# A change to a kernel

A Trainium2 kernel in raw Bass. Each change is traced through the code before it is run; then its result is given, and at the end why.

## The inputs

From the reference program:

~~~python
kernel_name = 'mk_macaron_d2_jaxref_r8_cc1d8a'
~~~

The reference program's inputs, by name, type and shape:

~~~text
L0_attn_in_features: float32 [8, 512, 128]
L0_attn_W_q: float32 [128, 128]
L0_attn_W_k: float32 [128, 128]
L0_attn_W_v: float32 [128, 128]
L0_attn_W_o: float32 [128, 128]
L0_ffn_router_w: float32 [128, 8]
L0_ffn_router_b: float32 [8]
L0_ffn_W1: float32 [8, 128, 512]
L0_ffn_b1: float32 [8, 512]
L0_ffn_W2: float32 [8, 512, 128]
L0_ffn_b2: float32 [8, 128]
L1_attn_rms_mix_w: float32 [128]
L1_attn_rms_ffn_w: float32 [128]
L1_attn_Wg: float32 [128, 128]
L1_attn_bg: float32 [128]
L1_attn_Wv: float32 [128, 128]
L1_attn_bv: float32 [128]
L1_attn_Wd: float32 [128, 128]
L1_attn_bd: float32 [128]
L1_attn_W_gate: float32 [384, 128]
L1_attn_W_up: float32 [384, 128]
L1_attn_W_out: float32 [128, 384]
L1_ffn_weight: float32 [128, 128]
L1_ffn_bias: float32 [128]
~~~

## The kernel

This version passes the check below. Parts that the changes do not touch are left out, as marked.

~~~python
from contextlib import ExitStack
import numpy as np
import concourse.bass as bass
from concourse import mybir
F32 = mybir.dt.float32
F32R = mybir.dt.float32r
BF16 = mybir.dt.bfloat16
U32 = mybir.dt.uint32
ALU = mybir.AluOpType
ACT = mybir.ActivationFunctionType
AX = mybir.AxisListType
NB = 8
S = 512
D = 128
NE = 8
NC = 4
NH = 16
NF = 3
HH = 4
NG = NH // HH
SB = 128
ORDER = [(1, (0, 1)), (1, (2, 3, 4)), (1, (5, 6, 7)), (2, (0, 1)), (2, (2, 3, 4)), (2, (5, 6, 7))]
PHASES = len(ORDER)
USES = [(m, b) for m, batches in ORDER for b in batches]
# ... lines 25 to 28 left out
        self.tiles, self.blocks = self.units * S // 128, (2 * self.units * S + NE * (SB - 1)) // SB
# ... lines 30 to 33 left out
PHASE = []
# ... lines 35 to 37 left out
OF_TILE = [f for f in range(PHASES) for _ in range(PHASE[f].tiles)]
OF_BLOCK = [f for f in range(PHASES) for _ in range(PHASE[f].blocks)]
NBLK, NTILE = len(OF_BLOCK), len(OF_TILE)
TILES, KB = max(p.tiles for p in PHASE), max(p.blocks for p in PHASE)
# ... lines 42 to 44 left out
FIRST_FILL = pieces_of(0, 0, PHASE[0].blocks * SB)
LATER_FILL = pieces_of(0, PHASE[0].blocks * SB, SLOTS) + pieces_of(1, 0, SLOTS)
PAIRS = [(p.block + k, min(2, p.blocks - k)) for p in PHASE for k in range(0, p.blocks, 2)]
# ... lines 48 to 64 stand in the diff
QR = 3
NEG = -1.0e38
MAGIC = 1.5 * 2.0 ** 23
# ... lines 68 to 74 stand in the diff
    "split": ("G1.35 S0.5+4", [], 1),
    "wquant": ("D0.85 D1.4 D1.3 P0.34 A0.25", [(3, 4)], 1),
    "prep": ("D1.3 G1.1 D0.15 A1.6 P0.57 A0.5 P0.8 D1.4 A0.2 D1.2", [(4, 5), (6, 7)], 2),
    "route": ("P0.23 D4.8", [(0, 1)], 1),
    "scat": ("G2.55+2.5", [], 1),
# ... lines 80 to 86 stand in the diff
           [(4, 5), (6, 7), (8, 9), (16, 17), (18, 19), (26, 27)], 1),
    "stack": ("S1.8+3.5", [], 1),
    "maxi": ("P0.6 D0.68 D0.68", [(0, 1, 2)], 1),
    "mrow": ("D1.2 P0.3 A0.58 S1.8+2.4", [(1, 2)], 1),
# ... lines 91 to 98 stand in the diff
              "A0.66<32,33 D0.72 P1<22 D0.72<36,39 P2.6 G1.4<16 D0.68<38,39",
              [(6, 7), (8, 9), (10, 11), (12, 13), (15, 16), (21, 22), (23, 25), (26, 27), (28, 30), (31, 32), (33, 35), (36, 37), (38, 40)], TAILS),
}
# ... lines 102 to 105 left out
def last_block(f):
    return PHASE[f].block + PHASE[f].blocks - 1
def follows(stage, u, k):
    if stage in ("first", "sload"):
# ... lines 110 to 120 left out
    if stage == "route":
        if k == 0:
            return [("prep", PHASE[u].unit + j, 9) for j in range(PHASE[u].units)] + [("first", 0, 1)]
        return [("comb", last_tile(u - 2), 1)] if u >= 2 else []
# ... lines 125 to 139 stand in the diff
        if k == 3:
            return [("proj", u - 1, 24)]
# ... lines 142 to 163 left out
    if stage == "mxb":
        return [("gated", u, 40)] if k == 0 else []
# ... lines 166 to 172 stand in the diff
    for stage, (text, holds, lanes) in STAGES.items():
        steps = []
        for k, item in enumerate(text.split()):
            item, _, after = item.partition("<")
            share, _, late = item[1:].partition("+")
            steps.append((item[0], float(share), float(late or 0.12), [int(x) for x in after.split(",")] if after else [k - 1]))
        plan[stage] = (steps, {x[0]: len(x) - 1 for x in holds}, {b: (x[0], i) for x in holds for i, b in enumerate(x[1:])})
        for u in range(counts[stage]):
            for k, step in enumerate(steps):
                lane = TAIL_LANE[u] if stage in ("mxa", "gated", "mxb") else u % lanes
                queues.setdefault((stage, lane, step[0]), []).append((u, k))
    before, after = {}, {}
    for (stage, _, _), queue in queues.items():
        for at, (u, k) in enumerate(queue):
# ... lines 187 to 192 left out
    while todo:
        x, seen = todo.pop()
        if seen:
            _, share, late, _ = plan[x[0]][0][x[2]]
# ... lines 197 to 201 left out
    done, free, bank_free, bank_of, rows = {}, dict.fromkeys("SPDAG", 0.0), dict.fromkeys(POOL_BANKS, 0.0), {}, []
    heads = dict.fromkeys(queues, 0)
    known = {}
    while heads:
        best = None
        for key, at in heads.items():
            stage, _, engine = key
# ... lines 209 to 221 left out
        start, _, key, u, k = best
        stage, _, engine = key
        steps, holds, ends = plan[stage]
        free[engine] = start + steps[k][1]
        done[stage, u, k] = free[engine] + steps[k][2]
# ... lines 227 to 238 left out
class Flow:
# ... lines 240 to 242 left out
    def place(self, u, name):
        if self.lane_of:
            lane = self.lane_of[u]
            return lane, self.lane_of[:u].count(lane) * len(self.steps) + self.steps[name]
        lane = u % len(self.sems)
        return lane, u // len(self.sems) * len(self.steps) + self.steps[name]
    def step(self, u, name):
        lane, n = self.place(u, name)
        assert self.count[lane] == n, (name, u, self.count, n)
        self.count[lane] += 1
        return self.sems[lane], 1
    def at(self, u, name):
        lane, n = self.place(u, name)
        return self.sems[lane], n + 1
class Waits:
    def __init__(self, e):
        self.e, self.seen = e, {}
    def wait_ge(self, sem, n):
        if self.seen.get(id(sem), 0) < n:
            self.e.wait_ge(sem, n)
            self.seen[id(sem)] = n
def build(nc, a, out):
    ctx = ExitStack()
    with ctx:
        def sb(name, shape, dt=F32):
            return ctx.enter_context(nc.sbuf_tensor(name, shape, dt))
        def sem(name):
            return ctx.enter_context(nc.semaphore(name))
        def flow(name, steps, lanes=1, lane_of=None):
            return Flow([sem(f"{name}_{i}") for i in range(lanes)], steps, lane_of)
# ... lines 273 to 287 stand in the diff
        P = sb("P", [128, PR, S])
        Va = [sb(f"Va{i}", [128, 4, NH, 16]) for i in range(2)]
        ob, hd = sb("ob", [128, S]), sb("hd", [128, 4, 128])
# ... lines 291 to 298 stand in the diff
        wqk = sb("wqk", [D, 4, D])
        wv = sb("wv", [D, D])
# ... lines 301 to 303 left out
        wga, wup = sb("wga", [D, 384]), sb("wup", [D, 384])
        wout = sb("wout", [128, NF, D])
# ... lines 306 to 319 stand in the diff
        gate = sb("gate", [128, NB, 2, 4])
        rt = sb("rt", [128, 5, 8 * TILES])
# ... lines 322 to 325 left out
        sm_a, sm_m = sb("sm_a", [128, 44]), sb("sm_m", [128, 104])
        sm_p, sm_f = [sb(f"sm_p{i}", [128, 144]) for i in range(2)], [sb(f"sm_f{i}", [128, 112]) for i in range(TAILS)]
# ... lines 328 to 341 stand in the diff
        s_y = [sem(f"s_y{n}") for n in range(YW)]
        l_yg = [sem(f"l_yg{n}") for n in range(YR)]
        s_qk = [sem("s_qk0"), sem("s_qk1")]
        l_stack = [sem(f"l_stack{n}") for n in range(QR)]
# ... lines 346 to 352 stand in the diff
        d_prep = flow("d_prep", "bn agg eps nm max dd ix fx den rec g1 g2 o1 o2 c", 2)
        p_prep = flow("p_prep", "rs", 2)
        t_route = flow("t_route", "n")
# ... lines 356 to 362 stand in the diff
        d_proj = flow("d_proj", "bn agg eps nm qc qs qr q2 kc ks kr k2 v")
        p_proj = flow("p_proj", "rs q k")
# ... lines 365 to 380 left out
        def flat(ap):
            return ap.rearrange("p j c -> p (j c)")
        def blocks(ap):
            return ap.rearrange("p (j c) -> p j c", c=128)
        def shared(stage, u, k, i=0):
            return bank[bank_of[stage, u, k][i]][:, :]
        def follow(engine, stages):
            live = {}
            for _, stage, u, k, by in rows:
                if by == engine:
                    if (stage, u) not in live:
                        live[stage, u] = stages[stage](u)
                    next(live[stage, u])
            assert all(next(part, None) is None for part in live.values())
# ... lines 395 to 413 left out
        def slots_written(w, f):
            w.wait_ge(s_slot[f % 2], 32 * sum(PHASE[g].tiles for g in range(f % 2, f + 1, 2)))
        def last_row(n):
# ... lines 417 to 424 stand in the diff
                e.dma_start(xs[:, 0, :, :], a["x"][0]).then_inc(l_x[0], 16)
                e.dma_start(small[:, 0:SMALL], a["small"]).then_inc(l_first, 16)
                e.dma_start(ident[:, :], a["ident"]).then_inc(l_first, 16)
                e.dma_start(rw0[:, :], a["rwt"]).then_inc(l_first, 16)
                e.dma_start(rwr[:, :], a["rwr"]).then_inc(l_first, 16)
# ... lines 430 to 436 stand in the diff
                    e.dma_start(zd[f][i:i + n].rearrange("(p j) d -> p j d", p=128), zeros[:, 0:n // 128, :]).then_inc(done, 16)
            def later():
# ... lines 439 to 448 left out
            def sload(n):
                e.dma_start(P[:, n, :], a["w1"][n]).then_inc(l_raw[n], 16)
# ... lines 451 to 462 stand in the diff
            def zin(n):
                f, (u, width) = OF_PAIR[n], PAIRS[n]
# ... lines 465 to 469 left out
                e.dma_start(zin_b[n % ZP][:, 0:width, :], zd[f % 2][k:k + SB * width].rearrange("(j p) d -> p j d", p=128)
                            ).then_inc(l_zin[n % ZP], 16)
# ... lines 472 to 482 stand in the diff
                k = u - PHASE[f].block
# ... lines 484 to 492 stand in the diff
            def proj(b):
                par = b % 2
# ... lines 495 to 503 left out
            def stack(n):
                b, g = divmod(n, NG)
                q_, k_ = Qs[n % QR], Ks[n % QR]
                w.wait_ge(s_qk[b % 2], QK * (b // 2 + 1))
                w.wait_ge(*d_init.at(0, "keys"))
                if n >= QR:
                    w.wait_ge(*t_sc.at(5 * (n - QR) + 4, "s"))
                for s_ in range(2):
                    for dst, src in ((k_, kd), (q_, qd)):
                        e.dma_start(dst[64 * s_:64 * s_ + ROWS, :, :],
                                    src[b % 2, HH * g + s_:HH * g + HH:2].rearrange("p r t -> r p t")
                                    ).then_inc(l_stack[n % QR], 16)
                yield
            def mrow(n):
# ... lines 518 to 524 left out
            def mxb(b):
                w.wait_ge(*d_mx[1].at(b, "x"))
# ... lines 527 to 534 stand in the diff
            w = Waits(e)
            freed, row = {}, {}
            def mm(o, lhs, rhs, start, stop, **kw):
                return e.matmul(o, lhs, rhs, start=start, stop=stop, **kw)
            def take(stage, u, k, *readers):
                for bk, reader in zip(bank_of[stage, u, k], readers, strict=True):
                    if bk in freed:
                        w.wait_ge(*freed[bk])
                    freed[bk] = reader
                return bank[bk][:, :]
# ... lines 545 to 548 left out
            def prep(q):
                z, lane = zb[:, q % ZR, :, :], q % 2
                w.wait_ge(l_first, 64)
                w.wait_ge(*a_prep.at(q, "z"))
                w.wait_ge(*p_init.at(0, "zero"))
# ... lines 554 to 558 left out
                for j in range(4):
                    t = mm(o[:, 8 * j:8 * j + 8], pb[lane][:, j * 128:(j + 1) * 128], rwt[:, :], j == 0, j == 3,
                           skip_group_check=True)
                t.then_inc(*t_prep.step(q, "logits"))
                yield
            def route(f):
# ... lines 565 to 571 left out
                mm(o[:, 8 * T:16 * T], ones[:, :], c, False, True, skip_group_check=True).then_inc(*t_route.step(f, "n"))
                yield
            def zin(n):
                o = take("zin", n, 1, a_zin.at(n, "z"))
                w.wait_ge(l_zin[n % ZP], 16 * (n // ZP + 1))
                turn(o, zin_b[n % ZP][:, 0:PAIRS[n][1], :]).then_inc(*t_zin.step(n, "z"))
                yield
            def hid(u):
# ... lines 580 to 582 left out
                w.wait_ge(l_wt[u % WR], 16 * (u // WR + 1))
# ... lines 584 to 586 left out
                t.then_inc(*t_hid.step(u, "h"))
                f = OF_BLOCK[u]
                k = u - PHASE[f].block
# ... lines 590 to 605 stand in the diff
                turn(take("proj", b, 4, a_proj.at(b, "zt")), blocks(ab[0][:, :])).then_inc(*t_proj.step(b, "z"))
                yield
                w.wait_ge(l_att, 64)
                for i, (k, name, reader) in enumerate(((6, "q0", "qc"), (8, "q1", "qs"), (16, "k0", "kc"), (18, "k1", "ks"))):
                    o = take("proj", b, k, d_proj.at(b, reader))
                    w.wait_ge(*a_proj.at(b, "zt"))
                    mm(o, wqk[:, i, :], z, True, True).then_inc(*t_proj.step(b, name))
                    yield
                o = take("proj", b, 26, d_proj.at(b, "v"))
                for j in range(4):
                    t = mm(o[:, j * 128:(j + 1) * 128], z[:, j * 128:(j + 1) * 128], wv[:, :], j == 0, j == 3,
                           skip_group_check=True)
# ... lines 618 to 621 left out
            def maxi(i):
# ... lines 623 to 626 left out
                def scores(a_, qb, col, start):
                    for s_ in range(2):
                        o, h, width, at = shared("maxi", i, 0, s_), 2 * a_ + s_, 128 * (qb + 1), (64 * s_, 0)
                        lhs, rhs = pair(Qs, h, n, slice(qb * 128, (qb + 1) * 128), ROWS), pair(Ks, h, n, slice(0, width), ROWS)
                        mm(o[:, col:col + width], lhs, rhs, start, False, skip_group_check=True, tile_position=at)
                def diags(*cols):
                    for s_ in range(2):
                        for col in cols:
                            t = mm(shared("maxi", i, 0, s_)[:, col:col + 128], identb[:, :], mask[:, :], False, True,
                                   skip_group_check=True)
# ... lines 637 to 651 left out
            def mrow(n):
# ... lines 653 to 710 left out
            def heads(b):
# ... lines 712 to 717 left out
                for j in range(4):
                    t = mm(o[:, j * 128:(j + 1) * 128], ob[:, j * 128:(j + 1) * 128], wo[:, :], j == 0, j == 3,
                           skip_group_check=True)
                t.then_inc(*t_head.step(b, "o"))
                yield
            def wquant(_):
                o = take("wquant", 0, 3, a_wq.at(0, "w"))
                w.wait_ge(*d_wq.at(0, "o"))
                e.transpose(o[:, 0:128], tb[0][0][:, 0, :], ident[:, :]).then_inc(*t_wq.step(0, "w"))
                yield
            def mx(v):
                def run(b):
                    t_, name = lane_t[TAIL_LANE[b]], ("mxa", "mxb")[v]
                    o = take(name, b, 9, a_mx[v].at(b, "zt"))
                    w.wait_ge(*p_mx[v].at(b, "o"))
# ... lines 733 to 740 stand in the diff
                        t = mm(o[:, j * 128:(j + 1) * 128], t_[1][:, j, :], wdT[:, :], False, j == 3, skip_group_check=True)
                    t.then_inc(*t_mx[v].step(b, "o"))
                    yield
                return run
            def gated(b):
# ... lines 746 to 752 left out
                for i, name in enumerate("gvd"):
                    o = take("gated", b, 8 + 2 * i, a_ga.at(b, name))
                    w.wait_ge(*a_ga.at(b, "xn"))
                    mm(o, wg3[:, i, :], xn, True, True).then_inc(*t_ga.step(b, name))
# ... lines 757 to 785 left out
        def vector_program(e):
            w = Waits(e)
            def begin():
                e.memset(mhalf, -0.5)
                e.memset(one8, 1.0)
                e.memset(rt[:, 0, :], 0.0).then_inc(*d_init.step(0, "half"))
            def first(_):
                w.wait_ge(l_first, 64)
                e.tensor_scalar(hb3, b3, 0.5, None, ALU.mult)
                e.tensor_copy(identb[:, :], ident[:, :]).then_inc(*d_init.step(0, "identb"))
                e.tensor_tensor(rwt[:, :], rw0[:, :], rwr[:, :], ALU.subtract).then_inc(*d_init.step(0, "rw"))
                yield
                e.memset(ones[:, :], 1.0).then_inc(*d_init.step(0, "ones"))
                w.wait_ge(l_const, 48)
# ... lines 800 to 808 stand in the diff
                for j in range(4):
                    t = e.bn_stats(st[:, j, :], src[:, j, :])
# ... lines 811 to 815 left out
            def shift(sm_, f, u):
                _, mv, ve, _, _ = stat_views(sm_)
                w.wait_ge(*f.at(u, "agg"))
                e.tensor_scalar(ve, mv[:, :, 1], 1e-5, None, ALU.add).then_inc(*f.step(u, "eps"))
            def minus(sm_, f, p, u):
                _, mv, _, rs_, nm = stat_views(sm_)
# ... lines 822 to 824 left out
            def prep(q):
# ... lines 826 to 866 left out
                e.tensor_tensor(o1[:, tiles, :], io, fx[:, :, 0:1].to_broadcast([128, 4, 8]), ALU.is_equal).then_inc(*f.step(q, "o1"))
                e.tensor_tensor(o2[:, tiles, :], io, fx[:, :, 1:2].to_broadcast([128, 4, 8]), ALU.is_equal).then_inc(*f.step(q, "o2"))
                w.wait_ge(*f.at(q, "o2"))
                e.tensor_tensor(cb[:, tiles, :], o1[:, tiles, :], o2[:, tiles, :], ALU.add).then_inc(*f.step(q, "c"))
                yield
            def route(f):
                g, o, T = d_route, shared("route", f, 0), PHASE[f].tiles
# ... lines 874 to 881 left out
                    w.wait_ge(*g.at(f, name))
                w.wait_ge(*t_route.at(f, "n"))
# ... lines 884 to 890 stand in the diff
                then(e.tensor_tensor_scan(inc, go_on, tot, 0.0, ALU.mult, ALU.add), "i")
                then(e.tensor_tensor(c4, by_e(inc)[:, :, T - 1:T].to_broadcast([128, 8, EB]),
# ... lines 893 to 898 left out
                then(e.tensor_tensor(by_e(base), by_e(base), by_e(tot), ALU.subtract), "b2")
# ... lines 900 to 904 left out
                then(e.tensor_tensor(rk[:, :, :], ends.unsqueeze(1).to_broadcast([128, KB, 8]),
                                     kth.unsqueeze(2).to_broadcast([128, KB, 8]), ALU.is_le), "k")
# ... lines 907 to 919 stand in the diff
                x, g = xs[:, b, j, :], gate[:, b, :, j:j + 1]
                w.wait_ge(l_yg[t % YR], 32 * (t // YR + 1))
                w.wait_ge(*d_prep.at(q, "c"))
                x_ready(w, q)
                e.scalar_tensor_tensor(out=x, in0=yg[t % YR][:, 0, :], scalar=g[:, 0, :], in1=x, op0=ALU.mult, op1=ALU.add
                                       ).then_inc(*d_comb.step(t, "y1"))
                w.wait_ge(*d_comb.at(t, "y1"))
# ... lines 927 to 929 left out
            def proj(b):
# ... lines 931 to 951 left out
                    e.tensor_tensor(ta, shared("proj", b, (6, 16)[i]), rot[:, 0, :], ALU.mult).then_inc(*f.step(b, c + "c"))
# ... lines 953 to 955 left out
                    e.tensor_tensor(zt, shared("proj", b, (8, 18)[i]), rot[:, 1, :], ALU.mult).then_inc(*f.step(b, c + "s"))
# ... lines 957 to 967 left out
                e.tensor_copy(Va[par][:, :, :, 0:8], shared("proj", b, 26).rearrange("p (j h d) -> p j h d", j=4, h=NH)
                              ).then_inc(*f.step(b, "v"))
# ... lines 970 to 979 left out
            def mrow(n):
# ... lines 981 to 1020 left out
            def scaled(f, u_, src, sm_, n):
                am, sc, rcp = sm_[:, 64:64 + n], sm_[:, 80:80 + n], sm_[:, 96:96 + n]
                e.tensor_reduce(am, src, AX.X, ALU.max, apply_absolute_value=True).then_inc(*f.step(u_, "am"))
                w.wait_ge(*f.at(u_, "am"))
                e.tensor_scalar(sc, am, 1.0 / 7.5, 1e-30, ALU.mult, ALU.max).then_inc(*f.step(u_, "sc"))
                w.wait_ge(*f.at(u_, "sc"))
                e.reciprocal(rcp, sc).then_inc(*f.step(u_, "rc"))
            def nearest(f, u_, u, r, t):
# ... lines 1029 to 1032 left out
                e.scalar_tensor_tensor(out=t, in0=r, scalar=MAGIC / 8, in1=u, op0=ALU.mult, op1=ALU.add).then_inc(*f.step(u_, "r1"))
# ... lines 1034 to 1037 left out
                e.scalar_tensor_tensor(out=u, in0=r, scalar=-0.125, in1=u, op0=ALU.mult, op1=ALU.add).then_inc(*f.step(u_, "r3"))
                w.wait_ge(*f.at(u_, "r3"))
                e.scalar_tensor_tensor(out=t, in0=t, scalar=1.0, in1=u, op0=ALU.mult, op1=ALU.min).then_inc(*f.step(u_, "mn"))
                w.wait_ge(*f.at(u_, "mn"))
# ... lines 1042 to 1048 stand in the diff
                w.wait_ge(*f.at(0, "rc"))
                e.tensor_tensor(g3(u), g3(src), sm_[:, 96:100].unsqueeze(2).to_broadcast([128, 4, 32]), ALU.mult
                                ).then_inc(*f.step(0, "u"))
# ... lines 1052 to 1080 left out
                    e.scalar_tensor_tensor(out=x, in0=blocks(shared(("mxa", "mxb")[v], b, 11)), scalar=0.5, in1=x, op0=ALU.mult,
                                           op1=ALU.add).then_inc(*f.step(b, "x"))
                    yield
                return run
            def gated(b):
                f, sm_, T, x = d_ga, sm_f[TAIL_LANE[b]], lane_t[TAIL_LANE[b]], xs[:, b, :, :]
                _, mv, ve, rs_, _ = stat_views(sm_)
# ... lines 1088 to 1114 left out
                e.tensor_scalar(t_, t_, 1.0 / D, 1e-6, ALU.mult, ALU.add).then_inc(*f.step(b, "t6"))
                yield
                for c in range(NF):
# ... lines 1118 to 1120 left out
                    e.scalar_tensor_tensor(out=flat(T[3]), in0=flat(T[3]), scalar=1.0, in1=shared("gated", b, 23 + 5 * c),
                                           op0=ALU.add, op1=ALU.mult).then_inc(*f.step(b, f"m{c}"))
# ... lines 1123 to 1127 left out
                    e.scalar_tensor_tensor(out=flat(h), in0=flat(T[3]), scalar=0.5, in1=shared("gated", b, 26 + 5 * c),
                                           op0=ALU.mult, op1=ALU.mult).then_inc(*f.step(b, f"h{c}"))
                    yield
                w.wait_ge(*t_ga.at(b, "o"))
                w.wait_ge(*p_ga.at(b, "x"))
# ... lines 1133 to 1139 stand in the diff
            w = Waits(e)
            def norm(dst, src, sm_, n=D):
                _, _, _, rs_, nm = stat_views(sm_)
# ... lines 1143 to 1145 left out
            def prep(q):
                f, sm_, lane, b = a_prep, sm_p[q % 2], q % 2, USES[q][1]
# ... lines 1148 to 1151 left out
                norm(zb[:, q % ZR, :, :], xs[:, b, :, :], sm_, D - 1).then_inc(*f.step(q, "z"))
# ... lines 1153 to 1156 left out
                e.activation(pb[lane][:, :], shared("prep", q, 4), ACT.Copy).then_inc(*f.step(q, "zt"))
# ... lines 1158 to 1161 left out
            def zin(n):
                w.wait_ge(*t_zin.at(n, "z"))
                if n >= ZH:
                    w.wait_ge(*t_hid.at(sum(PAIRS[n - ZH]) - 1, "h"))
                width = PAIRS[n][1]
# ... lines 1167 to 1176 stand in the diff
                w.wait_ge(*d_comb.at(4 * UNIT[1, b] + 3, "y2"))
                w.wait_ge(*d_proj.at(b, "nm"))
                if b:
                    w.wait_ge(*d_proj.at(b - 1, "k2"))
                norm(blocks(ab[0][:, :]), xs[:, b, :, :], sm_a).then_inc(*a_proj.step(b, "z"))
# ... lines 1182 to 1185 left out
                e.activation(ab[1][:, :], shared("proj", b, 4), ACT.Copy).then_inc(*a_proj.step(b, "zt"))
                yield
                for i, c in enumerate("qk"):
# ... lines 1189 to 1191 left out
                    e.activation(part[i][0][:, :], ab[2][:, :], ACT.Copy).then_inc(*a_proj.step(b, c + "0"))
                    yield
                    w.wait_ge(*d_proj.at(b, c + "r"))
                    e.activation(part[i][1][:, :], ab[0][:, :], ACT.Copy).then_inc(*a_proj.step(b, c + "1"))
                    yield
            def mrow(n):
# ... lines 1198 to 1247 left out
            def gated(b):
# ... lines 1249 to 1271 left out
                e.activation(flat(T[4]), shared("gated", b, 12), ACT.Tanh, bias=hb3[:, 2:3], scale=0.5).then_inc(*f.step(b, "d"))
# ... lines 1273 to 1284 left out
                e.activation(flat(T[2]), shared("gated", b, 21), ACT.Copy, scale=ffnw).then_inc(*f.step(b, "zf"))
                yield
                for c in range(NF):
                    w.wait_ge(*t_ga.at(b, f"g{c}"))
                    if c:
# ... lines 1290 to 1296 stand in the diff
            def root(sm_):
                _, _, ve, rs_, _ = stat_views(sm_)
                return e.tensor_tensor(rs_, ve, mhalf, ALU.pow)
            def prep(q):
# ... lines 1301 to 1303 left out
            def split(n):
                w.wait_ge(l_raw[n], 32)
                e.tensor_tensor(P[:, n, :], P[:, n, :], last_row(n), ALU.subtract).then_inc(*p_split.step(n, "w"))
# ... lines 1307 to 1315 left out
                yield
            def comb(t):
# ... lines 1318 to 1324 stand in the diff
                    e.indirect_dma_start(yg[t % YR][:, k, :], None, yd[f % 2][0:SB * PHASE[f].blocks],
                                         bass.IndirectOffsetOnAxis(ap=pos[:, f % 2, k, i:i + 1], axis=0)).then_inc(l_yg[t % YR], 16)
                yield
            def proj(b):
# ... lines 1329 to 1331 left out
                for c in "qk":
                    w.wait_ge(*d_proj.at(b, c + "s"))
                    e.tensor_tensor(ab[2][:, :], ab[2][:, :], ab[0][:, :], ALU.add).then_inc(*p_proj.step(b, c))
# ... lines 1335 to 1392 left out
        def _(e):
            sync_program(e)
        @block.tensor
        def _(e):
            tensor_program(e)
        @block.vector
        def _(e):
            vector_program(e)
        @block.scalar
        def _(e):
            scalar_program(e)
        @block.gpsimd
        def _(e):
            gpsimd_program(e)
def constants():
# ... lines 1408 to 1417 left out
    ident = np.eye(128, dtype=np.float32)
    q, k = np.arange(128)[:, None], np.arange(128)[None, :]
    mask = np.where(k > q, np.float32(NEG), np.float32(0.0)).astype(np.float32)
    tri = (q < k).astype(np.float32)
    return rot, ident, mask, tri
def kernel(**inputs):
# ... lines 1424 to 1427 left out
    rot, ident, mask, tri = constants()
    swap = np.arange(128) ^ 1
    Wq, Wk = g["L0_attn_W_q"], g["L0_attn_W_k"]
    small = np.zeros((128, SMALL), np.float32)
# ... lines 1432 to 1434 left out
    small[:, 89] = g["L1_attn_bv"]
    small[:, 90] = g["L1_attn_bd"]
# ... lines 1437 to 1451 stand in the diff
        "wv": g["L0_attn_W_v"].T,
        "wo": g["L0_attn_W_o"].T,
        "rwt": in_last(g["L0_ffn_router_w"], g["L0_ffn_router_b"]),
        "rwr": spread(g["L0_ffn_router_w"]),
# ... lines 1456 to 1462 stand in the diff
        "wout": g["L1_attn_W_out"].T.reshape(NF, 128, D).transpose(1, 0, 2),
        "wt": g["L1_ffn_weight"],
# ... lines 1465 to 1474 left out
~~~

## The check

Each version is built for the chip and then run in the instruction-level simulator with its race detector on. The run must end, and the outputs must be finite and agree with the reference within bounds. A version can fail by a data race, a semaphore race, a deadlock, NaN or inf, wrong values, a read of memory that it has not written, or a refusal by the build. The simulator fills memory that was never written with NaN and refuses most reads of bytes that still belong to an earlier tile.

## Change 1, to the kernel above

~~~diff
--- before.py
+++ after.py
@@ -48,17 +48,17 @@
 OF_PAIR = [OF_BLOCK[u] for u, _ in PAIRS]
 PAIR = {u + j: (n, j) for n, (u, w) in enumerate(PAIRS) for j in range(w)}
 EB = -(-TILES * 128 // SB)
-SMALL = 256 + 8 * TILES
+SMALL = 128 + 8 * TILES
+BIAS = (NE + 1) * 128
 ZR = 5
 ZP = 3
 ZH = 3
 HB = 4
-YW = 4
+YW = 3
 TAIL_LANE = (0, 1, 0, 2, 3, 1, 0, 2)
 TAILS = max(TAIL_LANE) + 1
 def lane_before(b):
     return max([p for p in range(b) if TAIL_LANE[p] == TAIL_LANE[b]], default=-1)
-WROW = 512 + 128
 WR = 5
 PR = 10
 YR = 5
@@ -68,7 +68,7 @@
 SCALE = 8.0 ** -0.5
 QPART, KPART = (0, 0, 1, 1, 0, 2), (0, 1, 0, 1, 2, 0)
 ROWS = 8 * len(QPART)
-POOL_BANKS = (0, 1, 3, 4, 6, 7)
+POOL_BANKS = (0, 1, 2, 3, 4, 6, 7)
 STAGES = {
     "first": ("D0.8 D1.7", [], 1),
     "sload": ("S0.95+6", [], 1),
@@ -80,7 +80,8 @@
     "wload": ("S1.3+4", [], 1),
     "zin": ("S0.5+2.7 P0.25 A0.38", [(1, 2)], 1),
     "hid": ("P0.92 A0.62", [(0, 1)], 1),
-    "res": ("P0.92 D0.32 S0.5+3.2", [], 1),
+    "bias": ("D1.2 D1.2 D1.2 D1.2", [], 1),
+    "res": ("P0.97 P0.97 A0.4 S0.5+3.2", [(0, 2)], 1),
     "comb": ("G2.5+2.5 D0.75", [], 1),
     "proj": ("D1.4 G1.1 D0.15 A1.6 P0.57 A0.55 P1 D0.68 P1<5 D0.68 G1.27 A0.6 D0.68 A0.6 D0.68 S2.6+4 P1<5 D0.68 P1<5 D0.68 G1.27 "
            "A0.6 D0.68 A0.6 D0.68 S2.6+4 P1.1<5 D0.68",
@@ -91,8 +92,8 @@
     "scor": ("P0.35 A0.6 A0.6 G0.4<1 G0.4<2", [(0, 1, 2)], 1),
     "val": ("P1 P1.1 P0.57 A0.57 P0.57 D0.55", [(4, 5)], 1),
     "heads": ("P0.52 A0.57 P1 D0.65", [(0, 1), (2, 3)], 1),
-    "mxa": ("D1.4 G1.1 D0.2 A1.6 D1.1 G1.1 D2.2 D2.9 G1.4 P0.92 A0.6 P1.8 D0.7", [(9, 10), (11, 12)], TAILS),
-    "mxb": ("D1.4 G1.1 D0.2 A1.6 D1.1 G1.1 D2.2 D2.9 G1.4 P0.92 A0.6 P1.8 D0.7 S0.1+3",
+    "mxa": ("D1.4 G1.1 D0.2 A1.6 D1.1 G1.1 D2.2 D2.9 G1.4 P0.92 A0.6 P1.15 D0.7", [(9, 10), (11, 12)], TAILS),
+    "mxb": ("D1.4 G1.1 D0.2 A1.6 D1.1 G1.1 D2.2 D2.9 G1.4 P0.92 A0.6 P1.15 D0.7 S0.1+3",
            [(9, 10), (11, 12)], TAILS),
     "gated": ("D1.4 G1.1 D0.8 G1.1 A1.6<2 A1.2<3,4 P0.57 A0.6 P1 A0.69 P1<7 A0.69 P1<7 A0.69 D2.6 P0.57 D0.75 A1.6 "
               "D0.25 G1.1 A1.2 P0.57 A0.6 P1<22 A0.66 D0.72 P1<22 D0.72 P1<22 A0.66<27,28 D0.72 P1<22 D0.72 P1<22 "
@@ -125,15 +126,17 @@
     if stage == "scat":
         return [("route", OF_TILE[u], 1)]
     if stage == "wload":
-        return [("route", OF_BLOCK[u], 1), ("res", u - WR, 1), ("split", NE - 1, 1)]
+        return [("route", OF_BLOCK[u], 1), ("hid", u - WR, 0), ("split", NE - 1, 1)]
     if stage == "zin":
         return [[("scat", last_tile(OF_PAIR[u]), 0), ("zin", u - ZP, 1)], [], [("hid", sum(PAIRS[u - ZH]) - 1, 0)] if u >= ZH else []][k]
     if stage == "hid":
-        return [[("zin", PAIR[u][0], 2), ("wload", u, 0)], [("res", u - HB, 0)]][k]
+        return [[("zin", PAIR[u][0], 2), ("wload", u, 0)] + ([("res", *PAIR[u - HB])] if u >= HB else []), []][k]
+    if stage == "bias":
+        return [("first", 0, 1)] if k == 0 else []
     if stage == "res":
-        return [[("hid", u, 1), ("res", u - 1, 1)], [("res", u - YW, 2)], []][k]
+        return [[("hid", PAIRS[u][0], 1), ("bias", 0, 3)], [("hid", sum(PAIRS[u]) - 1, 1)], [("res", u - YW, 3)], []][k]
     if stage == "comb":
-        return [("res", last_block(OF_TILE[u]), 2), ("comb", u - YR, 1)] if k == 0 else []
+        return [("res", PAIR[last_block(OF_TILE[u])][0], 3), ("comb", u - YR, 1)] if k == 0 else []
     if stage == "proj":
         if k == 0:
             return [("comb", 4 * UNIT[1, u] + 3, 1), ("proj", u - 1, 5)]
@@ -166,7 +169,8 @@
     return []
 def timetable():
     counts = {"first": 1, "sload": NE, "split": NE, "wquant": 1, "prep": 2 * NB, "route": PHASES, "scat": NTILE,
-              "wload": NBLK, "zin": len(PAIRS), "hid": NBLK, "res": NBLK, "comb": NTILE, "proj": NB, "stack": NB * NG,
+              "bias": 1,
+              "wload": NBLK, "zin": len(PAIRS), "hid": NBLK, "res": len(PAIRS), "comb": NTILE, "proj": NB, "stack": NB * NG,
               "maxi": 5 * NB * NG, "mrow": NB * NG, "scor": 5 * NB * NG, "val": NB * NG, "heads": NB, "mxa": NB, "gated": NB,
               "mxb": NB}
     plan, queues = {}, {}
@@ -273,15 +277,15 @@
         def tail_flow(name, steps):
             return flow(name, steps, TAILS, TAIL_LANE)
         bank = [ctx.enter_context(nc.psum_tensor(f"bank{i}", [128, 512], F32)) for i in range(8)]
-        y_bank, v_bank = bank[2], bank[5]
+        v_bank = bank[5]
         xs = sb("xs", [128, NB, 4, 128])
         zb = sb("zb", [128, ZR, 4, 128])
-        wt = [sb(f"wt{i}", [128, WROW]) for i in range(WR)]
+        wt = [sb(f"wt{i}", [128, 512]) for i in range(WR)]
         w2r = sb("w2r", [128, NE, 512])
         zin_b = [sb(f"zin{i}", [128, 2, 128]) for i in range(ZP)]
         zt = [sb(f"zt{i}", [128, 2, 128]) for i in range(ZH)]
         hb = [sb(f"hb{i}", [128, 4, 128]) for i in range(HB)]
-        yt = [sb(f"yt{i}", [128, 128]) for i in range(YW)]
+        yt = [sb(f"yt{i}", [128, 2, 128]) for i in range(YW)]
         yg = [sb(f"yg{i}", [128, 2, 128]) for i in range(YR)]
         Qs = [sb(f"Qs{i}", [128, HH // 2, S], BF16) for i in range(QR)]
         Ks = [sb(f"Ks{i}", [128, HH // 2, S], BF16) for i in range(QR)]
@@ -291,8 +295,9 @@
         ab = [sb(f"ab{i}", [128, S]) for i in range(3)]
         part = [[sb(f"{c}part{i}", [128, S], BF16) for i in range(3)] for c in "qk"]
         pb = [sb(f"pb{i}", [128, S]) for i in range(2)]
-        tb = [[sb(f"tb{i}{j}", [128, 4, 128]) for j in range(5)] for i in range(2)]
-        lane_t = [[t[:, :, :] for t in lane] for lane in tb]
+        lanes = [sb(f"tb{i}", [128, 20, 128]) for i in range(2)]
+        tb = [[lane[:, 4 * j:4 * j + 4, :] for j in range(5)] for lane in lanes]
+        lane_t = list(tb)
         lane_t += [[P[:, 5 * i + j, :].rearrange("p (j c) -> p j c", c=128) for j in range(5)] for i in range(2)]
         mr = sb("mr", [3 * HH, S], BF16)
         mb = sb("mb", [128, 4, HH, 3], BF16)
@@ -306,14 +311,15 @@
         wdT = sb("wdT", [D, D])
         ident = sb("ident", [128, 128])
         identb = sb("identb", [128, 128], BF16)
-        top = sb("top", [128, 128])
+        bias = sb("bias", [128, BIAS], BF16)
         mask = sb("mask", [128, 128], BF16)
         tri, ones = sb("tri", [128, 128], BF16), sb("ones", [128, 128], BF16)
         small = sb("small", [128, SMALL + 16])
         kth, iota = small[:, 0:KB], small[:, 80:88]
         b3, mixw, ffnw = small[:, 88:91], small[:, 91:92], small[:, 92:93]
         slots = small[:, 93:93 + EB]
-        biasb, go_on = small[:, 128:256], small[:, 256:SMALL]
+        go_on = small[:, 128:SMALL]
+        bias_in = lanes[0][0:3, 4:4 + NE + 1, :].rearrange("p e d -> p (e d)")
         hb3, mhalf, one8 = small[:, SMALL:SMALL + 3], small[:, SMALL + 4:SMALL + 8], small[:, SMALL + 8:SMALL + 16]
         rwt, rwr, rw0 = sb("rwt", [D, NE]), sb("rwr", [D, NE]), sb("rw0", [D, NE])
         o1, o2, cb = sb("o1", [128, TILES, 8]), sb("o2", [128, TILES, 8]), sb("cb", [128, TILES, 8], BF16)
@@ -328,14 +334,14 @@
         ix = [sb(f"ix{i}", [128, 4, 8], U32) for i in range(2)]
         qd = nc.dram_tensor("q_scratch", [2, NH, ROWS, S], BF16, kind="Internal").ap()
         kd = nc.dram_tensor("k_scratch", [2, NH, ROWS, S], BF16, kind="Internal").ap()
-        wd = nc.dram_tensor("w_scratch", [NE * 128, WROW], F32, kind="Internal").ap()
+        wd = nc.dram_tensor("w_scratch", [NE * 128, 512], F32, kind="Internal").ap()
         zd = [nc.dram_tensor(f"z_scratch{i}", [SLOTS, D], F32, kind="Internal").ap() for i in range(2)]
         yd = [nc.dram_tensor(f"y_scratch{i}", [SLOTS, D], F32, kind="Internal").ap() for i in range(2)]
         l_first, l_const, l_att, l_late, l_zero0, l_zero = (sem(n) for n in ("l_first", "l_const", "l_att", "l_late", "l_zero0",
                                                                                "l_zero"))
         l_x = [sem(f"l_x{b}") for b in range(NB)]
         l_raw = [sem(f"l_raw{n}") for n in range(NE)]
-        s_w, s_b2, l_w2 = sem("s_w"), sem("s_b2"), sem("l_w2")
+        s_w, l_w2, l_bias = sem("s_w"), sem("l_w2"), sem("l_bias")
         s_slot = [sem("s_slot0"), sem("s_slot1")]
         l_wt = [sem(f"l_wt{n}") for n in range(WR)]
         l_zin = [sem(f"l_zin{n}") for n in range(ZP)]
@@ -346,7 +352,8 @@
         l_row = [sem("l_row0"), sem("l_row1")]
         s_out = sem("s_out")
         QK = 16 * (len(QPART) + len(KPART))
-        d_init, p_init = flow("d_init", "half identb rw ones mask tri bank low top keys"), flow("p_init", "zero clear")
+        d_init, p_init = flow("d_init", "half identb rw ones mask tri bank keys"), flow("p_init", "zero clear")
+        d_bias = flow("d_bias", "z s p t q b")
         p_split = flow("p_split", "w")
         t_prep = flow("t_prep", "z logits", 2)
         a_prep = flow("a_prep", "z zt e", 2)
@@ -356,7 +363,7 @@
         d_route = flow("d_route", "t i c n e s b b2 p m1 p1 m2 p2 pos k k2 ei")
         t_zin, a_zin = flow("t_zin", "z"), flow("a_zin", "z")
         t_hid, a_hid = flow("t_hid", "h"), flow("a_hid", "h")
-        t_res, d_res = flow("t_res", "y"), flow("d_res", "y")
+        t_res, a_res = flow("t_res", "y0 y1"), flow("a_res", "y")
         d_comb = flow("d_comb", "y1 y2")
         t_proj = flow("t_proj", "z q0 q1 k0 k1 v")
         a_proj = flow("a_proj", "z zt q0 q1 k0 k1")
@@ -417,8 +424,6 @@
             return (flat(tb[1][2]), flat(tb[1][3]), flat(tb[1][4]), flat(tb[0][4]), ob[:, :], flat(hd), ab[0][:, :], ab[1][:, :])[n]
         def first_part(u):
             return wt[u % WR][:, 0:512]
-        def slot_bias(u):
-            return wt[u % WR][:, 512:WROW]
         def sync_program(e):
             w = Waits(e)
             def begin():
@@ -430,7 +435,8 @@
                 e.dma_start(xs[:, 1, :, :], a["x"][1]).then_inc(l_x[1], 16)
                 e.dma_start(flat(tb[1][0])[:, 0:128], a["tri"]).then_inc(l_const, 16)
                 e.dma_start(flat(tb[1][1])[:, 0:128], a["mask"]).then_inc(l_const, 16)
-                e.dma_start(flat(tb[0][1])[:, 0:128], a["wt"]).then_inc(l_const, 16)
+                e.dma_start(tb[0][0][:, 1, :], a["wt"]).then_inc(l_const, 16)
+                e.dma_start(bias_in, a["bias"]).then_inc(l_bias, 16)
             def fill(parts, done):
                 w.wait_ge(*p_init.at(0, "zero"))
                 for f, i, n in parts:
@@ -451,12 +457,11 @@
                 e.dma_start(last_row(n), a["wr"][n]).then_inc(l_raw[n], 16)
                 if n == NE - 1:
                     fill(FIRST_FILL, l_zero0)
-                    e.dma_start(wd[:, 512:WROW], a["b2"]).then_inc(s_b2, 16)
                     e.dma_start(w2r[:, :, :], a["w2"]).then_inc(l_w2, 16)
                 yield
             def split(n):
                 w.wait_ge(*p_split.at(n, "w"))
-                e.dma_start(wd[128 * n:128 * n + 128, 0:512], P[:, n, :]).then_inc(s_w, 16)
+                e.dma_start(wd[128 * n:128 * n + 128, :], P[:, n, :]).then_inc(s_w, 16)
                 if n == NE - 1:
                     later()
                 yield
@@ -472,11 +477,12 @@
                 if n == 5:
                     fill(LATER_FILL, l_zero)
                 yield
-            def res(u):
-                f = OF_BLOCK[u]
+            def res(n):
+                f, (u, width) = OF_PAIR[n], PAIRS[n]
                 k = SB * (u - PHASE[f].block)
-                w.wait_ge(*d_res.at(u, "y"))
-                e.dma_start(yd[f % 2][k:k + SB], yt[u % YW][:, :]).then_inc(s_y[u % YW], 16)
+                w.wait_ge(*a_res.at(n, "y"))
+                e.dma_start(yd[f % 2][k:k + SB * width].rearrange("(j p) d -> p j d", p=128), yt[n % YW][:, 0:width, :]
+                            ).then_inc(s_y[n % YW], 16)
                 yield
             def wload(u):
                 f = OF_BLOCK[u]
@@ -484,9 +490,8 @@
                 w.wait_ge(*d_route.at(f, "ei"))
                 if u == 0:
                     w.wait_ge(s_w, 16 * NE)
-                    w.wait_ge(s_b2, 16)
                 if u >= WR:
-                    w.wait_ge(*d_res.at(u - WR, "y"))
+                    w.wait_ge(*t_hid.at(u - WR, "h"))
                 row = e.value_load(ei[0:1, f % 2, k:k + 1], min_val=0, max_val=128 * (NE - 1))
                 e.dma_start(wt[u % WR][:, :], wd[bass.DynSlice(row, 128), :]).then_inc(l_wt[u % WR], 16)
                 yield
@@ -527,8 +532,8 @@
                 e.dma_start(out[b], xs[:, b, :, :]).then_inc(s_out, 16)
                 yield
             begin()
-            follow("S", {"sload": sload, "split": split, "wload": wload, "zin": zin, "res": res, "proj": proj, "stack": stack, "mrow": mrow,
-                         "mxb": mxb})
+            follow("S", {"sload": sload, "split": split, "wload": wload, "zin": zin, "res": res, "proj": proj, "stack": stack,
+                         "mrow": mrow, "mxb": mxb})
             w.wait_ge(s_out, 16 * NB)
             e.nop()
         def tensor_program(e):
@@ -590,16 +595,25 @@
                 w.wait_ge(*d_route.at(f, "ei"))
                 row[u] = e.value_load(ei[0:1, f % 2, k:k + 1], min_val=0, max_val=128 * (NE - 1))
                 yield
-            def res(u):
-                w2, at = w2r[:, :, :].rearrange("p e d -> p (e d)"), row.pop(u)
-                w.wait_ge(*a_hid.at(u, "h"))
+            def res(n):
+                w2, (first_u, width) = w2r[:, :, :].rearrange("p e d -> p (e d)"), PAIRS[n]
                 w.wait_ge(l_w2, 16)
-                if u:
-                    w.wait_ge(*d_res.at(u - 1, "y"))
-                for c in range(NC):
-                    t = mm(y_bank[:, 0:128], hb[u % HB][:, c, :], w2[:, bass.DynSlice(at * 4 + 128 * c, 128)], c == 0, c == NC - 1)
-                t.then_inc(*t_res.step(u, "y"))
-                yield
+                w.wait_ge(*d_init.at(0, "ones"))
+                w.wait_ge(*d_bias.at(0, "b"))
+                o = take("res", n, 0, a_res.at(n, "y"))
+                for j in range(2):
+                    if j < width:
+                        u, y = first_u + j, o[:, 128 * j:128 * j + 128]
+                        at = row.pop(u)
+                        w.wait_ge(*a_hid.at(u, "h"))
+                        mm(y, ones[:, :], bias[:, bass.DynSlice(at, 128)], j == 0, False, skip_group_check=True)
+                        for c in range(NC):
+                            t = mm(y, hb[u % HB][:, c, :], w2[:, bass.DynSlice(at * 4 + 128 * c, 128)], False, c == NC - 1,
+                                   skip_group_check=True)
+                        t.then_inc(*t_res.step(n, f"y{j}"))
+                    else:
+                        e.nop().then_inc(*t_res.step(n, f"y{j}"))
+                    yield
             def proj(b):
                 z = ab[1][:, :]
                 w.wait_ge(*a_proj.at(b, "z"))
@@ -733,8 +747,10 @@
                     turn(o, t_[0][:, :, :]).then_inc(*t_mx[v].step(b, "z"))
                     yield
                     o = take(name, b, 11, d_mx[v].at(b, "x"))
-                    w.wait_ge(*d_init.at(0, "top"))
-                    mm(blocks(o), top[:, :], biasb.unsqueeze(1).to_broadcast([128, 4, 128]), True, False, skip_group_check=True)
+                    w.wait_ge(*d_init.at(0, "ones"))
+                    w.wait_ge(*d_bias.at(0, "b"))
+                    mm(blocks(o), ones[:, :], bias[:, 128 * NE:BIAS].unsqueeze(1).to_broadcast([128, 4, 128]), True, False,
+                       skip_group_check=True)
                     w.wait_ge(*a_wq.at(0, "w"))
                     w.wait_ge(*a_mx[v].at(b, "zt"))
                     for j in range(4):
@@ -800,9 +816,27 @@
                 e.tensor_copy(mask[:, :], tb[1][1][:, 0, :]).then_inc(*d_init.step(0, "mask"))
                 e.tensor_copy(tri[:, :], tb[1][0][:, 0, :]).then_inc(*d_init.step(0, "tri"))
                 e.memset(v_bank[:, :], 0.0).then_inc(*d_init.step(0, "bank"))
-                e.memset(top[:, :], 0.0).then_inc(*d_init.step(0, "low"))
-                w.wait_ge(*d_init.at(0, "low"))
-                e.memset(top[0:1, :], 1.0).then_inc(*d_init.step(0, "top"))
+                yield
+            def bias_parts(_):
+                f, drop = d_bias, rt[0:3, 4, 0:2]
+                rows3 = bias[0:3, :]
+                w.wait_ge(l_bias, 16)
+                e.memset(bias[:, :], 0.0).then_inc(*f.step(0, "z"))
+                e.tensor_scalar(drop[:, 0:1], ident[0:3, 0:1], -1.0, None, ALU.add)
+                e.tensor_scalar(drop[:, 1:2], ident[0:3, 2:3], -1.0, None, ALU.mult).then_inc(*f.step(0, "s"))
+                w.wait_ge(*f.at(0, "z"))
+                e.tensor_copy(rows3, bias_in).then_inc(*f.step(0, "p"))
+                yield
+                w.wait_ge(*f.at(0, "p"))
+                e.scalar_tensor_tensor(out=bias_in, in0=rows3, scalar=drop[:, 0:1], in1=bias_in, op0=ALU.mult, op1=ALU.add
+                                       ).then_inc(*f.step(0, "t"))
+                yield
+                w.wait_ge(*f.at(0, "t"))
+                e.tensor_copy(rows3, bias_in).then_inc(*f.step(0, "q"))
+                yield
+                w.wait_ge(*f.at(0, "q"))
+                e.scalar_tensor_tensor(out=rows3, in0=rows3, scalar=drop[:, 1:2], in1=bias_in, op0=ALU.mult, op1=ALU.add
+                                       ).then_inc(*f.step(0, "b"))
                 yield
             def stats(src, sm_, f, u, names):
                 st, mv, ve, _, _ = stat_views(sm_)
@@ -884,7 +918,7 @@
                 if f:
                     w.wait_ge(*g.at(f - 1, "ei"))
                 if f >= 2:
-                    w.wait_ge(*t_res.at(last_block(f - 2), "y"))
+                    w.wait_ge(*t_res.at(PAIR[last_block(f - 2)][0], "y1"))
                     w.wait_ge(*d_comb.at(last_tile(f - 2), "y2"))
                 w.wait_ge(*d_init.at(0, "half"))
                 then(e.tensor_copy(by_e(tot), by_j(o[:, 8 * T:16 * T]).rearrange("p j e -> p e j")), "t")
@@ -907,13 +941,6 @@
                 then(e.tensor_reduce(fl, rk[:, :, :], AX.X, ALU.add), "k2")
                 e.tensor_scalar(ei[:, f % 2, :], fl, 7.0, 128.0, ALU.min, ALU.mult).then_inc(*g.step(f, "ei"))
                 yield
-            def res(u):
-                w.wait_ge(*t_res.at(u, "y"))
-                if u >= YW:
-                    w.wait_ge(s_y[u % YW], 16 * (u // YW))
-                e.tensor_tensor(yt[u % YW][:, :], y_bank[:, 0:128], slot_bias(u), ALU.add
-                                ).then_inc(*d_res.step(u, "y"))
-                yield
             def comb(t):
                 q, j = divmod(t, 4)
                 m, b = USES[q]
@@ -1042,7 +1069,7 @@
                 e.scalar_tensor_tensor(out=t, in0=r, scalar=-MAGIC / 8, in1=t, op0=ALU.mult, op1=ALU.add).then_inc(*f.step(u_, "r"))
             def wquant(_):
                 f, sm_ = d_wq, sm_f[0]
-                o, src, u, t = (tb[0][i][:, 0, :] for i in range(4))
+                o, src, u, t = (tb[0][0][:, i, :] for i in range(4))
                 g3 = lambda ap: ap.rearrange("p (n c) -> p n c", c=32)
                 w.wait_ge(l_const, 48)
                 scaled(f, 0, g3(src), sm_, 4)
@@ -1133,7 +1160,7 @@
                 e.tensor_tensor(x, x, blocks(shared("gated", b, 38)), ALU.add).then_inc(*f.step(b, "x"))
                 yield
             begin()
-            follow("D", {"first": first, "prep": prep, "route": route, "res": res, "comb": comb, "proj": proj,
+            follow("D", {"first": first, "bias": bias_parts, "prep": prep, "route": route, "comb": comb, "proj": proj,
                          "maxi": maxi, "mrow": mrow, "val": val, "heads": heads, "wquant": wquant, "mxa": mx(0), "mxb": mx(1),
                          "gated": gated})
         def scalar_program(e):
@@ -1167,10 +1194,17 @@
                 e.activation(flat(zt[n % ZH][:, 0:width, :]), shared("zin", n, 1)[:, 0:128 * width], ACT.Copy
                              ).then_inc(*a_zin.step(n, "z"))
                 yield
+            def res(n):
+                w.wait_ge(*t_res.at(n, "y1"))
+                if n >= YW:
+                    w.wait_ge(s_y[n % YW], 16 * (n // YW))
+                e.activation(flat(yt[n % YW][:, 0:PAIRS[n][1], :]), shared("res", n, 0)[:, 0:128 * PAIRS[n][1]], ACT.Copy
+                             ).then_inc(*a_res.step(n, "y"))
+                yield
             def hid(u):
                 w.wait_ge(*t_hid.at(u, "h"))
                 if u >= HB:
-                    w.wait_ge(*t_res.at(u - HB, "y"))
+                    w.wait_ge(*t_res.at(PAIR[u - HB][0], ("y0", "y1")[PAIR[u - HB][1]]))
                 e.activation(flat(hb[u % HB][:, :, :]), shared("hid", u, 0), ACT.Relu).then_inc(*a_hid.step(u, "h"))
                 yield
             def proj(b):
@@ -1290,7 +1324,7 @@
                         w.wait_ge(*d_ga.at(b, f"h{c - 1}"))
                     e.activation(flat(T[3]), shared("gated", b, 23 + 5 * c), ACT.Tanh, scale=0.5).then_inc(*f.step(b, f"g{c}"))
                     yield
-            follow("A", {"prep": prep, "zin": zin, "hid": hid, "proj": proj, "mrow": mrow,
+            follow("A", {"prep": prep, "zin": zin, "hid": hid, "res": res, "proj": proj, "mrow": mrow,
                          "scor": scor, "val": val, "heads": heads, "wquant": wquant, "mxa": mx(0), "mxb": mx(1), "gated": gated})
         def gpsimd_program(e):
             w = Waits(e)
@@ -1318,7 +1352,7 @@
                 f = OF_TILE[t]
                 i = t - PHASE[f].tile
                 for n in range(YW):
-                    w.wait_ge(s_y[n], 16 * ((last_block(f) + YW - n) // YW))
+                    w.wait_ge(s_y[n], 16 * ((PAIR[last_block(f)][0] + YW - n) // YW))
                 if t >= YR:
                     w.wait_ge(*d_comb.at(t - YR, "y2"))
                 for k in range(2):
@@ -1437,15 +1471,14 @@
     small[:, 91] = g["L1_attn_rms_mix_w"]
     small[:, 92] = g["L1_attn_rms_ffn_w"]
     small[:, 93:93 + EB] = SB * np.arange(EB)[None, :]
-    small[:, 128:256] = g["L1_ffn_bias"][None, :]
-    small[:, 256:SMALL] = (np.arange(8 * TILES) % TILES != 0)[None, :]
+    small[:, 128:SMALL] = (np.arange(8 * TILES) % TILES != 0)[None, :]
     def in_last(w, last):
         return np.concatenate([w[..., :D - 1, :], last[..., None, :]], -2)
     def spread(w):
         return in_last(np.repeat(w[..., D - 1:, :], D, -2), np.zeros_like(w[..., 0, :]))
     w1 = in_last(g["L0_ffn_W1"], g["L0_ffn_b1"])
     w2 = g["L0_ffn_W2"].reshape(NE, NC, 128, D).transpose(2, 0, 1, 3).reshape(128, NE, 512)
-    b2 = np.repeat(g["L0_ffn_b2"][:, None, :], 128, 1)
+    bias = np.concatenate([g["L0_ffn_b2"].reshape(-1), g["L1_ffn_bias"]])
     arrays = {
         "x": g["L0_attn_in_features"].reshape(NB, 4, 128, D).transpose(0, 2, 1, 3),
         "wqk": np.stack([Wq.T, Wq[swap].T, Wk.T, Wk[swap].T], 1),
@@ -1456,7 +1489,7 @@
         "wr": spread(g["L0_ffn_W1"]),
         "w1": w1,
         "w2": w2,
-        "b2": b2.reshape(NE * 128, D),
+        "bias": np.stack([bias] * 3),
         "wg3": np.stack([g["L1_attn_Wg"].T, g["L1_attn_Wv"].T, g["L1_attn_Wd"].T], 1),
         "wga": g["L1_attn_W_gate"].T,
         "wup": g["L1_attn_W_up"].T,
~~~

### Trace

1. The diff, hunk by hunk.
 - Constants: `SMALL` 128+8*TILES, `BIAS`=1152, `YW`=3, `WROW` gone, bank 2 joins `POOL_BANKS`.
 - `STAGES`: new `bias` (four D steps); `res` becomes P, P, A, S with a bank held over steps 0 to 2; P times in `mxa`/`mxb`.
 - `follows` and `timetable`: `wload` depends on `hid`, `hid` step 0 on `res`, `res` counted by pairs, `comb` on `res` step 3.
 - Buffers: `y_bank` and `top` go, `wt` is 512 wide, `yt` is [128,2,128], `lanes` holds `tb`, bf16 `bias`, f32 view `bias_in`, `wd` is 512 wide.
 - Semaphores: `s_b2` out, `l_bias` in, `d_init` loses low/top, `d_bias` added, `t_res` y0/y1, `a_res` replaces `d_res`.
 - Sync: bias load, pairwise `res` store, `wload` wait on `t_hid`.
 - Tensor: paired `res` with a bias matmul, `mx` bias from `bias`.
 - Vector: `bias_parts`, `res` removed, route wait, `wquant` operands. Scalar: `res` and the `hid` wait. Gpsimd: `comb` wait. Host: arrays.

2. Sizes. TILES=12, EB=12, KB=31 ((3072+1016)//128); the two-batch phases have 23 blocks. `small` columns 0:31, 80:93 and 93:105 stay below 128, and `go_on` takes 128:224=SMALL on host and chip. `wt` and `small` shrink by more than `bias` and `yt` grow, with `top` gone too, so space falls.

3. `bias_in` is `lanes[0][0:3, 4:13, :]`, 1152 floats, loaded from a [3,1152] array. Who else uses those bytes early? `wquant` uses `tb[0][0][:, i, :]`, lane rows 0 to 3. `last_row` uses `tb[0][4]`, rows 16 to 19. The first `mxa` on lane 0 comes after comb, thus after `res`, which waits `d_bias` "b". The definition of `zeros` is left out, so nothing is claimed on it. `l_const` still gets three increments (48), and `l_bias` has its own single DMA.

4. Does the split give the bias? `drop` 0 is ident[:,0]-1 = 0,-1,-1, and `drop` 1 is -ident[:,2] = 0,0,-1. After "p" all rows hold p=bf(b). After "t" row 0 is b and rows 1 and 2 are b-p. After "q" the bf16 rows are p, q, q. After "b" row 0 is bf(b)=p, row 1 is q and row 2 is bf(b-p-q). With `ones` as lhsT the sum is p+q+r; rows 3 and up were zeroed by "z". The values are right.

5. Ordering inside it. The copy waits "z" (1). The next waits "p" (3), which covers both `drop` writes, since the queue is strict FIFO and "s" is counted. "t" and "q" are each waited. Both SBUF inputs and the pointer scalar start at partition 0, so the quadrant hang does not apply. `drop` lives in `rt[0:3, 4, 0:2]`. Could route(0) overwrite it before step 4? Route follows two preps with many steps, while bias follows only `first`; the priority lines are left out, but the short bias chain is ready far earlier. The four yields match four D steps.

6. `first` still has two yields. `d_init` order is half, identb, rw, ones, mask, tri, bank, keys; the keys writer is left out, and its step follows bank as the assert needs.

7. `res` matmuls, n=0: `PAIRS[0]`=(0,2). j=0 starts with start=True, which clears the bits of the whole bank in all quadrants. Its four f32 matmuls add. j=1 writes columns 128:256 with start=False; their bits are clear, so the bias matmul overwrites and the rest add. The Trainium skill's PSUM page gives this idiom for disjoint columns of one bank. `DynSlice(at, 128)` on `bias` spans at most 896:1024 < 1152; `at*4+128*c` is as before. `mx` reads 1024:1152, the L1 bias, matching the host order.

8. The bank: `take("res", n, 0, a_res.at(n, "y"))` records the Scalar copy as reader, and the next taker waits it. The hold (0,2) ends at that A step, and `shared("res", n, 0)` reads the same bank. Bank 2 has no user left in the printed lines; 5 stays out of the pool.

9. `hb`: hid(u) on Scalar waits `t_res` of u-4, y0 or y1 by position. For u=4 that is (0,0), value 1; for u=5, (0,1), value 2; u=6 is (1,0), value 3. Tensor's hid(u) is planned after that res step, and res(n) after the hid of its own blocks, so no cycle. `row` holds at most a few registers, popped once per block.

10. `wload(5)` waits `t_hid.at(0)`; `wt` has only `hid` as reader now that `slot_bias` is gone. `wd` loads wait `s_w` 128 first. `row` and column widths agree at 512.

11. `yt` and `s_y`: res(3) on Scalar waits s_y[0] ≥ 16; res(4) waits s_y[1] ≥ 16. One store per slot is in flight. Comb for phase 0: last block 22 is pair 11; (11+3-n)//3 gives 4, 4, 4 for n=0,1,2, and pairs 0 to 11 give four each. The store `(j p) d -> p j d` puts block j at k+128j. `yd` reuse by phase f+2 is held by route's wait on comb of f-2.

12. Width-1 pairs: 23 and 31 are odd, so each phase ends with one. There Tensor does `e.nop().then_inc(*t_res.step(n, f"y{j}"))`. The PSUM page warns that a nop's increment can fire before the matmul completes. For n=11, y0=23 and y1=24. The reader of the output waits 24, which needs both increments, so the copy itself is safe if earlier counts are in. Can a smaller value be met by the nop? hid(26) waits 23; if the nop lands first, `hb[2]` could be overwritten early. Scalar's res(11) waits 24, and when planned before hid(26), `Waits` skips the 23.

13. The wait of res(10) for 22 could also, on the chip, be met by 21 plus early increments. Res(11)'s matmuls separate the nop from res(10)'s last matmul, and they wait on `a_hid` of block 22. The open question is whether the simulator lets a nop's increment pass a matmul of the same queue; the printed lines do not say. If it does, this is a semaphore race.

14. Host: `bias` concatenates 1024 and 128 values; `b2` is gone along with its DMA. Stage dictionaries: `bias` on D, `res` on P, A and S only; all four engines match the step letters. `wquant` transposes `tb[0][0][:, 0, :]`, which is `o`, as written.

15. Weighing: arithmetic, bank reuse and counts close. The riskiest new access is the Scalar read of the shared `res` bank, closed by `w.wait_ge(*t_res.at(n, "y1"))` with both increments needed. The nop increment on odd pairs remains the sole real doubt, a possible semaphore race rather than a certain one. The forecast is a pass.

Verdict before the run: it passes the check (chance of passing: 66 in 100).

### Result

The version failed with a semaphore race.

~~~text
SemaphoreRace: Activation (I-20306) waits for semaphore $169 t_res_0 >= 22, which can be met by PE (I-4735) (incremented it to 22) and also by PE (I-4775) (incremented it to 24): on hardware the wait may pass after either.
~~~

## Trying a fix

Step 13 found it. Activation's wait for 22 is that of `res(10)`; PE I-4735 is its last "y1" matmul. I-4775, named at 24, is the `e.nop()` of width-1 pair 11, whose increment nothing orders after the matmuls. It must follow "y0".

~~~diff
--- before.py
+++ after.py
@@ -613,4 +613,5 @@
                         t.then_inc(*t_res.step(n, f"y{j}"))
                     else:
+                        w.wait_ge(*t_res.at(n, "y0"))
                         e.nop().then_inc(*t_res.step(n, f"y{j}"))
                     yield
~~~

TensorE now waits for 23 before the nop of pair 11 adds the 24th, so that increment follows those the wait for 22 counted; every odd phase gets the same order. Counts and space stay as they were. The awaited matmul is already issued on the same queue, so no cycle arises. What remains is a fault hidden behind this one, such as the use of `rt` by `drop` or left-out readers of the new buffers. Chance of passing: 85 in 100.

The patched version passed the check.

The run confirms that waiting for 23 before the nop removes the reported race; the patched version was not run on a chip. It cures the fault and keeps the paired `res`. At the end of each phase the Tensor queue now waits for the last block's matmul. "Activation's wait for 22 is that of `res(10)`" is a guess at the left-out order: `hid(25)` waits for the same value, and `Waits` emits only the first of the two. If the flagged wait is that of `hid(25)`, the bytes it guards are those of `hb[1]`, which the matmuls of block 21 read. The nop is the fault in either case.

## Why change 1 failed

The deciding rule is on the PSUM page of the Trainium skill. A nop runs on the sequencer, which waits only until earlier matmuls are dispatched, so its increment can land while they run. Before the change each block of `res` ended in a matmul that carried the increment itself, and no nop touched `t_res`.

On a chip the failing form can let Activation copy unfinished sums, or touch the bank during a matmul write. How often is not run: the later wait on `a_hid` for block 22 narrows the window, but nothing printed ties that wait to pair 10's completion.

The trace in hindsight. Step 13 found the exact pair, then left it open: "The open question is whether the simulator lets a nop's increment pass a matmul of the same queue; the printed lines do not say." Step 12 had already cited the PSUM page's warning, which settles it for the chip, and the check runs a race detector. That was reason to forecast a failure.

Step 15 then called the Scalar copy "closed by" `w.wait_ge(*t_res.at(n, "y1"))` "with both increments needed". That holds for pair 11's wait for 24, but pair 10's wait for 22 can be met by one increment of its own pair and an early one from the nop. Step 12 also excused the wait for 23 on a schedule condition that it did not establish. The same nop exposes that wait if it is emitted, and the patched version orders it too.

One sum in step 2 is also wrong, without bearing on the result. Per partition, `wt` and `small` shrink by 2560 + 512 = 3072 bytes, while `bias` and `yt` grow by 2304 + 1024 = 3328. Space falls only because `top` frees another 512.

To carry over. When a change pads a semaphore count with an increment on a Tensor `nop`, test the waits for values just below that count too, since the nop can stand in for a matmul still in flight. A nop increment says nothing of the completion of the matmuls before it, unless a wait or an explicit drain orders the nop after them.
